# A change to a kernel

A Trainium2 kernel in raw Bass. Each change is traced through the code before it is run; then its result is given, and at the end why.

## The inputs

From the reference program:

~~~python
kernel_name = 'mk_xattn_ffn_d2_seqx_r4_55fe3f'
~~~

The reference program's inputs, by name, type and shape:

~~~text
x: float32 [4, 1024, 256]
ctx_1024: float32 [4, 64, 256]
mask_Bx1xSxS2_ik0: int32 [4, 1, 1024, 64]
L0_xattn_Wq: float32 [256, 256]
L0_xattn_bq: float32 [256]
L0_xattn_Wk: float32 [256, 256]
L0_xattn_bk: float32 [256]
L0_xattn_Wv: float32 [256, 256]
L0_xattn_bv: float32 [256]
L0_xattn_Wo: float32 [256, 256]
L0_xattn_bo: float32 [256]
L0_ffn_q_w: float32 [256, 256]
L0_ffn_k_w: float32 [256, 256]
L0_ffn_v_w: float32 [256, 256]
L0_ffn_out_w: float32 [256, 256]
L0_ffn_gate_w: float32 [256, 256]
L0_ffn_gate_b: float32 [256]
L0_ffn_scale_w: float32 [16, 16]
L0_ffn_n1_g: float32 [256]
L0_ffn_n1_b: float32 [256]
L0_ffn_n2_g: float32 [256]
L0_ffn_n2_b: float32 [256]
L0_ffn_moe_gate_w: float32 [256, 8]
L0_ffn_moe_gate_b: float32 [8]
L0_ffn_w1: float32 [8, 256, 512]
L0_ffn_b1: float32 [8, 512]
L0_ffn_ln_g: float32 [8, 512]
L0_ffn_ln_b: float32 [8, 512]
L0_ffn_w2: float32 [8, 512, 256]
L0_ffn_b2: float32 [8, 256]
L0_ffn_res_scale: float32 [8]
L1_xattn_Wq: float32 [256, 256]
L1_xattn_bq: float32 [256]
L1_xattn_Wk: float32 [256, 256]
L1_xattn_bk: float32 [256]
L1_xattn_Wv: float32 [256, 256]
L1_xattn_bv: float32 [256]
L1_xattn_Wo: float32 [256, 256]
L1_xattn_bo: float32 [256]
L1_ffn_Wg: float32 [8, 256]
L1_ffn_W1: float32 [8, 512, 256]
L1_ffn_W2: float32 [8, 256, 512]
L1_ffn_W3: float32 [8, 512, 256]
~~~

## The kernel

This version passes the check below. Parts that the changes do not touch are left out, as marked.

~~~python
import concourse.bass as bass
from concourse import mybir
from contextlib import ExitStack
fp32 = mybir.dt.float32
bf16 = mybir.dt.bfloat16
i32 = mybir.dt.int32
u32 = mybir.dt.uint32
ALU = mybir.AluOpType
ACT = mybir.ActivationFunctionType
X = mybir.AxisListType.X
ds = bass.ds
P = 128
B, S, D = 4, 1024, 256
SC = 64
H = 16
DK = D // H
HALVES = D // P
TOKENS = B * S
TILES = TOKENS // P
CT = 4
CW = CT * P
CHUNKS = TOKENS // CW
HH = H // HALVES
EPS = 1e-5
FILL = -2.0 ** 60
SCALE = 1.0 / DK ** 0.5
class Kit:
# ... lines 28 to 42 left out
    def sb(self, name, shape, dt=fp32):
        return self.ctx.enter_context(self.nc.sbuf_tensor(self.prefix + name, shape, dt))
    def ps(self, name, shape):
        return self.ctx.enter_context(self.nc.psum_tensor(self.prefix + name, shape, fp32))
    def sem(self, name):
        semaphore = self.ctx.enter_context(self.nc.semaphore(self.prefix + name))
        self.numbers.append(semaphore.num)
        return semaphore
def bc(ap, axis, shape):
    return ap.unsqueeze(axis).broadcast_to(shape)
def later(k, first):
    return not isinstance(k, int) or k >= first
# ... lines 55 to 59 left out
        self.w, self.loaded, self.issued = w, kit.sem("loaded"), False
# ... lines 61 to 74 left out
    ident, eps_pow, headmask = k_["ident"], k_["eps_pow"], k_["headmask"]
# ... lines 76 to 79 left out
        sb, ps, sem = kit.sb, kit.ps, kit.sem
# ... lines 81 to 89 left out
        stats, mv = sb("stats", [P, 2, CT, 6]), sb("mv", [P, 2, CT, 2])
        var, rstd = sb("var", [P, 2, CT]), sb("rstd", [P, 2, CT])
# ... lines 92 to 102 left out
        rows = ps("rows", [P, HALVES, CW])
# ... lines 104 to 107 left out
        stats_done, ln_stats, var_done, rstd_ready = sem("stats_done"), sem("ln_stats"), sem("var_done"), sem("rstd_ready")
# ... lines 109 to 146 left out
                def moments(c):
                    par = c % 2
                    if c == 1 and rest_loaded is not None:
                        dve.wait_ge(rest_loaded, 16)
                    for t in range(CT):
                        nc.vector.bn_stats(stats[:, par, t], x_sb[:, CT * c + t]).then_inc(stats_done, 1)
                    if c >= 2:
                        dve.wait_ge(xn_ready, CT * (c - 1))
                        dve.wait_ge(var_done, c - 1)
                    for t in range(CT):
                        dve.wait_ge(stats_done, CT * c + t + 1)
                        nc.vector.bn_aggr(mv[:, par, t], stats[:, par, t]).then_inc(ln_stats, 1)
# ... lines 159 to 178 left out
                def invert(c):
                    dve.wait_ge(den_psum, c + 1)
                    if c >= 1:
                        dve.wait_ge(spread_psum, c)
                    nc.vector.reciprocal(rden[:], front[:, 0, 0:P]).then_inc(rden_ready, 1)
# ... lines 184 to 504 left out
GH = 4
# ... lines 506 to 512 left out
        sb, ps, sem = kit.sb, kit.ps, kit.sem
# ... lines 514 to 517 left out
        stats, mv = sb("stats", [P, CT, 6]), sb("mv", [P, CT, 2])
        var, rstd = sb("var", [P, CT]), sb("rstd", [P, CT])
# ... lines 520 to 527 left out
        loaded, blk_made = sem("loaded"), sem("blk_made")
        stats_done, ln_stats, var_done, rstd_ready = sem("stats_done"), sem("ln_stats"), sem("var_done"), sem("rstd_ready")
# ... lines 530 to 537 left out
        def batches(eng, chunk, flags=False):
# ... lines 539 to 740 left out
def self_attention(nc, attn, ident, q_parts, k_parts, v_dram, m_dram, x_sb, n2_b):
# ... lines 742 to 765 left out
    with ExitStack() as ctx:
        kit = Kit(nc, ctx, "sa_")
        sb, ps, sem = kit.sb, kit.ps, kit.sem
# ... lines 769 to 795 left out
        with nc.Block() as block:
# ... lines 797 to 821 left out
                def body(g, turn, s, turn1, s1):
                    if g + 2 < GROUPS:
                        if g >= 1:
                            sp.wait_ge(pv_done, 2 * KT * g)
                        load(g + 2, (s + 2) % SETS, g == 0)
                    pass_max(2 * g + 1, s, 1)
                    if g + 1 < GROUPS:
                        pass_max(2 * g + 2, s1, 0)
# ... lines 830 to 917 left out
            def _(act):
# ... lines 919 to 922 left out
                def body(g, turn, s, turn1, s1):
                    for qc in range(2):
                        n = 2 * g + qc
                        for i in range(GH * KT):
# ... lines 927 to 930 left out
                            nc.scalar.activation(ex[kt % 2][:, head], bps[(2 * (2 * s + qc) + i) % 3][:], ACT.Exp,
                                                 scale=SCALE).then_inc(exp_done, 1)
# ... lines 933 to 938 left out
            def _(pe):
# ... lines 940 to 984 left out
                def body(g, turn, s, turn1, s1):
                    for qc in range(2):
                        n = 2 * g + qc
                        base, offset = first_use(n), 0
# ... lines 989 to 1021 left out
                groups(body)
# ... lines 1023 to 1028 stand in the diff
def attention_out(nc, src_sb, attn, ident, eps_pow, w, logits, top, topi, gathered_in, load_vectors):
    with ExitStack() as ctx:
        kit = Kit(nc, ctx, "ao_")
        sb, ps, sem = kit.sb, kit.ps, kit.sem
        turnstile = sem("turnstile")
        wg, wo = sb("wg", [P, HALVES, D]), sb("wo", [P, HALVES, D])
# ... lines 1035 to 1041 stand in the diff
        var, rstd = ([sb(f"{n}{i}", [P, CT]) for i in range(2)] for n in ("var", "rstd"))
# ... lines 1043 to 1049 stand in the diff
        stats_done, ln_stats, var_done, rstd_ready = sem("stats_done"), sem("ln_stats"), sem("var_done"), sem("rstd_ready")
        yn_ready, yg_ready, xr_ready = sem("yn_ready"), sem("yg_ready"), sem("xr_ready")
# ... lines 1052 to 1058 left out
        with nc.Block() as block:
            @block.sync
            def _(sp):
# ... lines 1062 to 1065 left out
                for dst, name in ((wo, "out_w"), (wr, "moe_gate_w")):
                    sp.dma_start(dst[:], whole(name)).then_inc(loaded, 16)
# ... lines 1068 to 1077 stand in the diff
                    par = c % 2
                    pool.wait_ge(ln_stats, CT * (c + 1))
                    if c >= 2:
                        pool.wait_ge(yn_ready, CT * (c - 1))
                    nc.gpsimd.tensor_tensor(var[par][:], mv[par][:, :, 1], eps_pow[:, 0], ALU.add).then_inc(var_done, 1)
                    pool.wait_ge(var_done, c + 1)
                    nc.gpsimd.tensor_tensor(rstd[par][:], var[par][:], eps_pow[:, 1], ALU.pow).then_inc(rstd_ready, 1)
                def scale(c):
                    par = c % 2
                    pool.wait_ge(yn_ready, CT * (c + 1))
                    nc.gpsimd.tensor_tensor(xr[par][:], xr[par][:], bc(n1g[:], 1, [P, CT, D]), ALU.mult).then_inc(yg_ready, 1)
# ... lines 1089 to 1094 stand in the diff
            def _(act):
                def evacuate_outT(c):
# ... lines 1097 to 1101 left out
                def gate(c):
                    act.wait_ge(gate_psum, c + 1)
                    for half in range(HALVES):
                        nc.scalar.activation(gps[:, half], gps[:, half], ACT.Tanh, bias=gbh[:, half:half + 1],
                                             scale=0.5).then_inc(th_ready, 1)
# ... lines 1107 to 1115 left out
            def _(dve):
# ... lines 1117 to 1130 left out
                def moments(c):
                    if c >= 2:
                        dve.wait_ge(yn_ready, CT * (c - 1))
                        dve.wait_ge(var_done, c - 1)
                    for t in range(CT):
                        if t % 2 == 0:
                            dve.wait_ge(y_ready, 2 * c + t // 2 + 1)
                        nc.vector.bn_stats(stats[c % 2][:, t], y[c % 2][:, t]).then_inc(stats_done, 1)
                    passed(dve, stats_done, CT * (c + 1), turnstile)
                    for t in range(CT):
                        nc.vector.bn_aggr(mv[c % 2][:, t], stats[c % 2][:, t]).then_inc(ln_stats, 1)
# ... lines 1142 to 1149 left out
                def route(c):
                    dve.wait_ge(lg_psum, c + 1)
                    nc.vector.tensor_tensor(logits[:, CT * c:CT * (c + 1), :],
                                            xps[:, 0, 0:CT * E8].rearrange("p (t e) -> p t e", t=CT),
                                            bc(br[:], 1, [P, CT, E8]), ALU.add).then_inc(lg_ready, 1)
                    dve.wait_ge(lg_ready, c + 1)
                    for t in range(CT * c, CT * (c + 1)):
                        nc.vector.max(out=top[:, t], in_=logits[:, t]).then_inc(top_done, 1)
                    for t in range(CT * c, CT * (c + 1)):
                        dve.wait_ge(top_done, t + 1)
                        nc.vector.max_index(out=topi[:, t], in_max=top[:, t], in_values=logits[:, t])
                nc.vector.memset(zero[:], 0.0).then_inc(zero_made, 1)
                dve.wait_ge(gate_loaded, 32)
                nc.vector.tensor_scalar(gbh[:], gb[:], 0.5, None, ALU.mult).then_inc(gbh_made, 1)
                steps((residual, 0), (moments, 0), (apply_gate, 1), (route, -2), (normalize, 0))
            @block.tensor
            def _(pe):
# ... lines 1167 to 1215 left out
def make_prefix(nc, kit, tri, ones):
    return dict(pre=kit.ps("prefix", [P, TILES * E8]), tot=kit.ps("totals", [P, TILES * E8]),
                tot_sb=kit.sb("tot_sb", [P, TILES, E8]), incl=kit.sb("incl", [P, TILES, E8]),
                one=kit.sb("one", [P, TILES]), tri=tri, ones=ones)
def prefix_products(nc, pe, pf, marks, done):
# ... lines 1221 to 1227 stand in the diff
        sb, sem = kit.sb, kit.sem
        turnstile = sem("turnstile")
        pf = make_prefix(nc, kit, tri, ones)
# ... lines 1231 to 1240 left out
        iota_made, step, marks_ready, products = sem("iota_made"), sem("step"), sem("marks_ready"), sem("products")
        delta_ready, exp_ready, slots_ready, scattered = sem("delta_ready"), sem("exp_ready"), sem("slots_ready"), sem("scattered")
        with nc.Block() as block:
# ... lines 1244 to 1247 left out
            def _(pool):
                nc.gpsimd.iota(iota8[:], [[1, E8]], base=0, channel_multiplier=0,
                               allow_small_or_imprecise_dtypes=True).then_inc(iota_made, 1)
# ... lines 1251 to 1260 stand in the diff
                act.wait_ge(delta_ready, 1)
                nc.scalar.activation(delta[:], delta[:], ACT.Exp).then_inc(exp_ready, 1)
# ... lines 1263 to 1267 left out
            def _(dve):
# ... lines 1269 to 1298 left out
                nc.vector.tensor_copy(slot_i[:], slot[:]).then_inc(slots_ready, 1)
                link(nc.vector.tensor_tensor(past[:], bc(iotam[:], 2, [1, MT, E8]), bc(end[0:1, :], 1, [1, MT, E8]), ALU.is_ge))
                link(nc.vector.tensor_reduce(texp[:], past[:], axis=X, op=ALU.add))
                link(nc.vector.tensor_scalar(tile_expert[:], texp[:], float(E8 - 1), None, ALU.min))
                dve.wait_ge(exp_ready, 1)
                link(nc.vector.tensor_scalar(total[:], delta[:], 1.0, None, ALU.add))
# ... lines 1305 to 1317 stand in the diff
        stats, mv = sb("stats", [P, 2, 6]), sb("mv", [P, 2, 2])
        var, rstd = sb("var", [P, 2]), sb("rstd", [P, 2])
# ... lines 1320 to 1323 left out
        yps = [ps(f"yps{i}", [P, F1]) for i in range(2)]
        x_loaded = [sem(f"x_loaded{i}") for i in range(U)]
# ... lines 1326 to 1342 stand in the diff
            @block.sync
            def _(sp):
                def load(k, j):
# ... lines 1346 to 1352 stand in the diff
                for k in range(AHEAD):
                    load(k, k)
                turns(sp, body)
                for i in range(U):
                    sp.wait_ge(y_stored[i], 16 * len(range(i, MT, U)))
            @block.tensor
# ... lines 1359 to 1365 stand in the diff
                                                   ident[:])
                    last.then_inc(xT_psum, 1)
# ... lines 1368 to 1374 stand in the diff
                                                start=(half == 0), stop=(half == HALVES - 1))
                    last.then_inc(h_psum, 1)
                def body(k, turn, j, ahead):
# ... lines 1378 to 1389 stand in the diff
                def outputs(k, j):
                    e = expert(pe, k)
                    pe.wait_ge(hT_ready, k + 1)
                    pe.wait_ge(y_ready, k + 1)
                    for f in range(FK):
                        last = nc.tensor.matmul(yps[j % 2][:, 0:D], hT[j % 2][:, f], ew["w2"][:, f, ds(e, 1), :],
# ... lines 1396 to 1398 left out
                for k in range(AHEAD):
                    transpose_x(k, 0, k)
                    hidden(k, k)
                turns(pe, body)
                outputs(MT - 1, (MT - 1) % U)
            @block.scalar
# ... lines 1405 to 1429 stand in the diff
                for k in range(AHEAD):
# ... lines 1431 to 1438 stand in the diff
                    dve.wait_ge(h_psum, k + 1)
                    nc.vector.tensor_tensor(hb[j][:], hps[j % 2][:], ew["b1"][:, ds(e, 1), :].rearrange("p o f -> p (o f)"),
                                            ALU.add).then_inc(hb_ready, 1)
                    dve.wait_ge(hb_ready, k + 1)
                    nc.vector.bn_stats(stats[:, j % 2], hb[j][:]).then_inc(stats_done, 1)
                    passed(dve, stats_done, k + 1, turnstile)
                    nc.vector.bn_aggr(mv[:, j % 2], stats[:, j % 2]).then_inc(ln_stats, 1)
                def apply_norm(k, j):
                    dve.wait_ge(rstd_ready, k + 1)
                    nc.vector.tensor_scalar(hb[j][:], hb[j][:], mv[:, j % 2, 0:1], rstd[:, j % 2:j % 2 + 1], ALU.subtract,
                                            ALU.mult).then_inc(hn_ready, 1)
                def finish(k, j):
                    e = expert(dve, k)
                    dve.wait_ge(y_psum, k + 1)
                    dve.wait_ge(xb_ready, k + 3)
# ... lines 1454 to 1462 stand in the diff
                dve.wait_ge(ew["b_loaded"], ew["b_count"])
                nc.vector.tensor_tensor(ew["b2"][:], ew["b2"][:], bc(ew["rs"][:], 2, [P, E8, D]), ALU.mult).then_inc(ew["b2_scaled"], 1)
                dve.wait_ge(ew["b2_scaled"], 1)
                nc.vector.memset(var[:], 0.0).then_inc(xb_ready, 2)
                nc.vector.memset(rstd[:], 0.0).then_inc(y_ready, 2)
                for k in range(AHEAD):
# ... lines 1469 to 1474 left out
            def _(pool):
                def make_rstd(k, j):
                    par = slice(j % 2, j % 2 + 1)
                    pool.wait_ge(ln_stats, k + 1)
                    nc.gpsimd.tensor_tensor(var[:, par], mv[:, j % 2, 1:2], eps_pow[:, 0, 0:1], ALU.add).then_inc(var_done, 1)
                    pool.wait_ge(var_done, k + 1)
                    nc.gpsimd.tensor_tensor(rstd[:, par], var[:, par], eps_pow[:, 1, 0:1], ALU.pow).then_inc(rstd_ready, 1)
# ... lines 1482 to 1496 stand in the diff
                add_b2(0, 0, 0)
# ... lines 1498 to 1583 stand in the diff
                trif=sb("trif", [P, P]), tri=sb("tri", [P, P], bf16), ones=sb("ones", [P, P], bf16))
def make_constants(nc, kit, k, load):
    made = kit.sem("constants_made")
    with nc.Block() as block:
# ... lines 1588 to 1591 left out
        def _(pool):
# ... lines 1593 to 1605 left out
            link(nc.gpsimd.affine_select(out=k["headmask"][:], in_=k["headmask"][:], compare_op=ALU.is_ge, fill=0.0,
                                         base=DK - 1, pattern=[[DK, HH]], channel_multiplier=-1))
# ... lines 1608 to 1610 left out
            link(nc.gpsimd.tensor_copy(k["tri"][:], k["trif"][:]))
            link(nc.gpsimd.memset(k["ones"][:], 1.0))
def load_inputs(sp, kit, x_sb, x, context):
# ... lines 1614 to 1619 left out
    sp.dma_start(x_sb[:, CT:], tiles[:, CT:]).then_inc(rest_loaded, 16)
# ... lines 1621 to 1623 left out
def self_attention_moe(nc, kit, x_sb, k, w, make_next_context, next_layer):
    q_parts = nc.dram_tensor("q_parts", (2, GROUPS, GH, AROWS, S), bf16, kind="Internal").ap()
# ... lines 1626 to 1638 stand in the diff
        logits, top = own.sb("logits", [P, TILES, E8]), own.sb("top", [P, TILES, E8])
        topi = own.sb("topi", [P, TILES, E8], u32)
        ew = dict(b1=own.sb("b1", [P, E8, F1]), b2=own.sb("b2", [P, E8, D]), rs=own.sb("rs", [P, E8]),
                  g=own.sb("g", [P, FK, E8]), bt=own.sb("bt", [P, FK, E8]), b_loaded=own.sem("b_loaded"), b2_scaled=own.sem("b2_scaled"))
# ... lines 1643 to 1656 left out
        with ExitStack() as ctx2:
            ek = Kit(nc, ctx2, "ew_")
            ew.update(w1=ek.sb("w1", [P, HALVES, E8, F1]), w2=ek.sb("w2", [P, FK, E8, D]), w_loaded=ek.sem("w_loaded"))
            def load_weights(sp):
                next_context.issue(sp)
                loads = [(ew["w1"][:, half], w["w1"][:, half * P:(half + 1) * P, :].rearrange("e p f -> p e f"))
# ... lines 1663 to 1672 stand in the diff
NV = 5
def token_scores(nc, x_sb, ident, eps_pow, w, sc, sc_rows, xn_dram, out):
    with ExitStack() as ctx:
        kit = Kit(nc, ctx, "ts_")
        sb, ps, sem = kit.sb, kit.ps, kit.sem
        turnstile = sem("turnstile")
        wg = sb("wg", [P, HALVES, E8])
        stats, mv = [sb(f"stats{i}", [P, CT, 6]) for i in range(2)], [sb(f"mv{i}", [P, CT, 2]) for i in range(2)]
        var, rstd = sb("var", [P, 2, CT]), sb("rstd", [P, 2, CT])
# ... lines 1682 to 1687 left out
        loaded, x_stored = sem("loaded"), sem("x_stored")
        xn_stored, spread = [sem(f"xn_stored{i}") for i in range(2)], sem("spread")
        stats_done, ln_stats, var_done, rstd_ready = sem("stats_done"), sem("ln_stats"), sem("var_done"), sem("rstd_ready")
# ... lines 1691 to 1696 left out
        with nc.Block() as block:
            @block.sync
            def _(sp):
# ... lines 1700 to 1702 left out
                def body(i, par, c, more):
                    sp.wait_ge(xn_ready, CT * (c + 1))
                    sp.dma_start(xv[:, ds(CT * c, CT), :], xn[par][:]).then_inc(xn_stored[par], 16)
                    if c >= 1:
                        spread_scores(c - 1)
# ... lines 1708 to 1719 left out
            def _(dve):
                def moments(c, par):
                    if later(c, 2):
                        dve.wait_ge(xn_ready, CT * (c - 1))
                    for t in range(CT):
                        nc.vector.bn_stats(stats[par][:, t], x_sb[:, ds(CT * c + t, 1), :]).then_inc(stats_done, 1)
                    passed(dve, stats_done, CT * (c + 1), turnstile)
                    for t in range(CT):
                        nc.vector.bn_aggr(mv[par][:, t], stats[par][:, t]).then_inc(ln_stats, 1)
                def body(i, par, c, more):
                    if more:
                        moments(c + 1, 1 - par)
                    dve.wait_ge(rstd_ready, c + 1)
                    dve.wait_ge(ln_stats, CT * (c + 1))
                    if later(c, 2):
                        dve.wait_ge(xn_stored[par], 16 * i)
                        dve.wait_ge(xnT_psum, c - 1)
                    for t in range(CT):
                        nc.vector.tensor_scalar(xn[par][:, t], x_sb[:, ds(CT * c + t, 1), :], mv[par][:, t, 0:1],
                                                rstd[:, par, t:t + 1], ALU.subtract, ALU.mult).then_inc(xn_ready, 1)
# ... lines 1740 to 1742 left out
            def _(pool):
                def body(i, par, c, more):
                    pool.wait_ge(ln_stats, CT * (c + 1))
                    nc.gpsimd.tensor_tensor(var[:, par], mv[par][:, :, 1], eps_pow[:, 0], ALU.add).then_inc(var_done, 1)
                    pool.wait_ge(var_done, c + 1)
                    nc.gpsimd.tensor_tensor(rstd[:, par], var[:, par], eps_pow[:, 1], ALU.pow).then_inc(rstd_ready, 1)
                turns(pool, body)
            @block.scalar
            def _(act):
# ... lines 1752 to 1757 left out
                def body(i, par, c, more):
                    act.wait_ge(xnT_psum, c + 1)
                    nc.scalar.activation(xnT[par][:], tps[par][:], ACT.Copy).then_inc(xnT_ready, 1)
                    if later(c, 1):
                        evacuate_scores(c - 1, 1 - par)
# ... lines 1763 to 1778 left out
                def body(i, par, c, more):
                    pe.wait_ge(xn_ready, CT * (c + 1))
                    for t in range(CT):
                        for half in range(HALVES):
                            last = nc.tensor.transpose(tps[par][:, half, t * P:(t + 1) * P],
                                                       xn[par][:, t, half * P:(half + 1) * P], ident[:])
                    last.then_inc(xnT_psum, 1)
                    if later(c, 1):
                        scores(c - 1, 1 - par)
# ... lines 1788 to 1790 left out
def choose_tokens(nc, k, sc, sc_rows, idx, wt, load_experts, gather):
    STEPS, TRIED, EARLY = 15, 3, 3
# ... lines 1793 to 1795 left out
        sb, sem = kit.sb, kit.sem
# ... lines 1797 to 1799 left out
        digits, shift, tries = (sb(n, [P, STEPS, TRIED], i32) for n in ("digits", "shift", "tries"))
        lane, same = sb("lane", [P, P], i32), sb("same", [P, P], bf16)
# ... lines 1802 to 1907 left out
                nc.tensor.transpose(thr, keys[:], k["ident"][0:E8, 0:E8]).then_inc(thr_psum, 1)
                pe.wait_ge(marked, 2)
                nc.tensor.matmul(tot[:], k["ones"][:], marks[:].rearrange("p m e t -> p (m e t)"), start=True, stop=True)
# ... lines 1911 to 1962 left out
                        note(nc.vector.tensor_tensor(trineg[:], k["tri"][:], k["ones"][:], ALU.subtract))
                    if i == 2:
                        link(nc.vector.memset(place[:], 0.0))
                        note(nc.vector.tensor_copy(place[:, 3 * LOW:4 * LOW], k["ident"][0:LOW, 0:LOW]))
# ... lines 1967 to 2021 left out
        sb, ps, sem = kit.sb, kit.ps, kit.sem
        w1, w3, w2 = weights
        xg, first_gathered, gathered, gather = gathers
# ... lines 2025 to 2033 left out
        scattered = sem("scattered")
        xT_psum, xT_ready, h1_psum, h3_psum, silu_ready, h_ready = (sem("xT_psum"), sem("xT_ready"), sem("h1_psum"),
                                                                    sem("h3_psum"), sem("silu_ready"), sem("h_ready"))
        y_psum, y_ready, warm_set = sem("y_psum"), sem("y_ready"), sem("warm_set")
# ... lines 2038 to 2149 left out
        own = Kit(nc, ctx, "tc_")
# ... lines 2151 to 2156 left out
        xg = [own.sb(f"xg{e}", [P, CAPT, D]) for e in range(4)]
        first_gathered = [own.sem(f"first_gathered{a}") for a in range(CAPT)]
        gathered = [own.sem(f"gathered{i}") for i in range(3)]
        def gather(pool, e):
            for a in range(CAPT):
                pool.indirect_dma_start(out=xg[e % 4][:, a, :], out_offset=None, in_=xn_dram,
                                        in_offset=bass.IndirectOffsetOnAxis(ap=idx[:, e, a:a + 1], axis=0)
                                        ).then_inc(first_gathered[a] if e == 0 else gathered[e % 3], 16)
# ... lines 2165 to 2177 left out
        x_sb = kit.sb("x", [P, TILES, D])
# ... lines 2179 to 2188 left out
def kernel(**inputs):
# ... lines 2190 to 2219 left out
    for name, array in arrays.items():
        array = np.ascontiguousarray(array)
        feeds["in_" + name] = array
        aps[name] = nc.dram_tensor("in_" + name, array.shape, mybir.dt.from_np(array.dtype), kind="ExternalInput").ap()
# ... lines 2224 to 2227 left out
~~~

## The check

Each version is built for the chip and then run in the instruction-level simulator with its race detector on. The run must end, and the outputs must be finite and agree with the reference within bounds. A version can fail by a data race, a semaphore race, a deadlock, NaN or inf, wrong values, a read of memory that it has not written, or a refusal by the build. The simulator fills memory that was never written with NaN and refuses most reads of bytes that still belong to an earlier tile.

## Change 1, to the kernel above

~~~diff
--- before.py
+++ after.py
@@ -1023,6 +1023,7 @@
                 weigh_values(UNITS - 1, KT - 1, (GROUPS - 1) % SETS, (GROUPS - 1) // SETS)
                 transpose_out(UNITS, out_use(UNITS), out_use(UNITS) % 2)
 E8 = 8
+ROW = D + 8
 MT = TILES + E8 - 1
 F1 = 512
 FK = F1 // P
@@ -1035,7 +1036,7 @@
         wr, br = sb("wr", [P, HALVES, E8]), sb("br", [P, E8])
         gb, n1g, n1b = sb("gb", [P, HALVES]), sb("n1g", [P, D]), sb("n1b", [P, D])
         gbh = sb("gbh", [P, HALVES])
-        zero = sb("zero", [P, D])
+        zero, spare = sb("zero", [P, D]), sb("spare", [P, MT, ROW - D], i32)
         outT, ogT = ([sb(f"{n}{i}", [P, HALVES, CW]) for i in range(2)] for n in ("outT", "ogT"))
         y, xr = ([sb(f"{n}{i}", [P, CT, D]) for i in range(2)] for n in ("y", "xr"))
         stats, mv = ([sb(f"{n}{i}", [P, CT, k]) for i in range(2)] for n, k in (("stats", 6), ("mv", 2)))
@@ -1043,7 +1044,7 @@
         xrT = sb("xrT", [P, HALVES, CW])
         tps, gps, yps, xps = (ps(n, [P, HALVES, CW]) for n in ("tps", "gps", "yps", "xps"))
         gate_loaded, loaded, cleared = sem("gate_loaded"), sem("loaded"), sem("cleared")
-        zero_made, gbh_made = sem("zero_made"), sem("gbh_made")
+        zero_made, spare_made, gbh_made = sem("zero_made"), sem("spare_made"), sem("gbh_made")
         outT_psum, outT_ready = sem("outT_psum"), sem("outT_ready")
         gate_psum, th_ready, og_ready, y_psum, y_ready = (sem("gate_psum"), sem("th_ready"), sem("og_ready"),
                                                           sem("y_psum"), sem("y_ready"))
@@ -1068,10 +1069,12 @@
                 for dst, name in ((br, "moe_gate_b"), (n1g, "n1_g"), (n1b, "n1_b")):
                     sp.dma_start(dst[:], w[name].partition_broadcast(P)).then_inc(loaded, 16)
                 load_vectors(sp)
+                rows = gathered_in.rearrange("(k p) d -> p k d", p=P)
                 sp.wait_ge(zero_made, 1)
-                sp.dma_start(gathered_in.rearrange("(k p) d -> p k d", p=P),
-                             bc(zero[:], 1, [P, MT, D])).then_inc(cleared, 16)
-                sp.wait_ge(cleared, 16)
+                sp.dma_start(rows[:, :, 0:D], bc(zero[:], 1, [P, MT, D])).then_inc(cleared, 16)
+                sp.wait_ge(spare_made, 1)
+                sp.dma_start(rows[:, :, D:ROW], spare[:].bitcast(fp32)).then_inc(cleared, 16)
+                sp.wait_ge(cleared, 32)
             @block.gpsimd
             def _(pool):
                 def invert(c):
@@ -1089,6 +1092,7 @@
                     pool.wait_ge(yg_ready, c + 1)
                     nc.gpsimd.tensor_tensor(src_sb[:, CT * c:CT * (c + 1)], xr[par][:], bc(n1b[:], 1, [P, CT, D]),
                                             ALU.add).then_inc(xr_ready, 1)
+                nc.gpsimd.iota(spare[:], [[P, MT], [0, ROW - D]], base=TOKENS, channel_multiplier=1).then_inc(spare_made, 1)
                 pool.wait_ge(loaded, 16 * 5)
                 steps((invert, 0), (scale, 0))
             @block.scalar
@@ -1221,7 +1225,7 @@
     nc.tensor.matmul(pf["pre"][:], pf["tri"][:], marks[:].rearrange("p t e -> p (t e)"), start=True, stop=True)
     nc.tensor.matmul(pf["tot"][:], pf["ones"][:], marks[:].rearrange("p t e -> p (t e)"), start=True,
                      stop=True).then_inc(done, 1)
-def route_tokens(nc, w, src_sb, logits, top, topi, tri, ones, wsum, slot_i, tile_expert, gathered_in,
+def route_tokens(nc, w, src_rows, logits, top, topi, tri, ones, wsum, slot_i, tile_expert, gathered_in,
                  load_weights):
     with ExitStack() as ctx:
         kit = Kit(nc, ctx, "rt_")
@@ -1251,10 +1255,14 @@
                 pool.wait_ge(iota_made, 1)
                 nc.gpsimd.iota(iotam[:], [[1, MT]], base=0, channel_multiplier=0,
                                allow_small_or_imprecise_dtypes=True).then_inc(iota_made, 1)
+                pool.wait_ge(iota_made, 2)
+                nc.gpsimd.iota(src_rows[:, :, D:ROW].bitcast(i32), [[P, TILES], [0, ROW - D]], base=0, channel_multiplier=1
+                               ).then_inc(iota_made, 1)
+                pool.wait_ge(iota_made, 3)
                 pool.wait_ge(slots_ready, 1)
                 for t in range(TILES):
                     pool.indirect_dma_start(out=gathered_in, out_offset=bass.IndirectOffsetOnAxis(ap=slot_i[:, t:t + 1], axis=0),
-                                            in_=src_sb[:, t, :], in_offset=None).then_inc(scattered, 16)
+                                            in_=src_rows[:, t, :], in_offset=None).then_inc(scattered, 16)
                 pool.wait_ge(scattered, 16 * TILES)
             @block.scalar
             def _(act):
@@ -1305,13 +1313,14 @@
                 link(nc.vector.reciprocal(total[:], total[:]))
                 link(nc.vector.tensor_tensor(delta[:], delta[:], total[:], ALU.mult))
                 link(nc.vector.tensor_tensor(wsum[:], delta[:], total[:], ALU.add))
-def expert_tiles(nc, ident, eps_pow, w, ew, spent, tile_expert, gathered_in, gathered_out):
+def expert_tiles(nc, ident, eps_pow, w, ew, tile_expert, gathered_in, moe_out):
     U, AHEAD = 4, 3
     with ExitStack() as ctx:
         kit = Kit(nc, ctx, "ex_")
         sb, ps, sem = kit.sb, kit.ps, kit.sem
         turnstile = sem("turnstile")
-        xg = [b[:].rearrange("p t e -> p (t e)") for b in spent] + [sb(f"xg{i}", [P, D]) for i in range(len(spent), U)]
+        xg = [sb(f"xg{i}", [P, ROW]) for i in range(U)]
+        token = [sb(f"token{i}", [P, 1], i32) for i in range(U)]
         xb = [sb(f"xb{i}", [P, D]) for i in range(U)]
         xT = [sb(f"xT{i}", [P, HALVES, P]) for i in range(2)]
         hb = [sb(f"hb{i}", [P, F1]) for i in range(U)]
@@ -1326,17 +1335,13 @@
         y_stored = [sem(f"y_stored{i}") for i in range(U)]
         xT_psum, xT_ready, h_psum, hb_ready, stats_done, ln_stats = (sem("xT_psum"), sem("xT_ready"), sem("h_psum"),
                                                                      sem("hb_ready"), sem("stats_done"), sem("ln_stats"))
+        token_kept = sem("token_kept")
         var_done, rstd_ready, hn_ready = sem("var_done"), sem("rstd_ready"), sem("hn_ready")
         hT_psum, hT_ready, y_psum, xb_ready, y_ready = (sem("hT_psum"), sem("hT_ready"), sem("y_psum"), sem("xb_ready"),
                                                         sem("y_ready"))
         def turns(eng, body):
-            for j in range(U):
-                body(j, 0, j, True)
-            with eng.Fori(1, MT // U) as i:
-                for j in range(U):
-                    body(i * U + j, i, j, True)
-            for k in range(MT // U * U, MT):
-                body(k, k // U, k % U, False)
+            for k in range(MT):
+                body(k, k // U, k % U, k + AHEAD < MT)
         def expert(eng, k):
             return eng.value_load(tile_expert[0:1, ds(k, 1)], min_val=0, max_val=E8 - 1)
         with nc.Block() as block:
@@ -1346,7 +1351,7 @@
                     sp.dma_start(xg[j][:], gathered_in[ds(P * k, P), :]).then_inc(x_loaded[j], 16)
                 def body(k, turn, j, ahead):
                     if ahead:
-                        if later(k, 1):
+                        if k >= 1:
                             passed(sp, xb_ready, k + 2, turnstile)
                             passed(sp, xT_psum, k, turnstile)
                         load(k + AHEAD, (j + AHEAD) % U)
@@ -1359,7 +1364,7 @@
             def _(pe):
                 def transpose_x(k, turn, j):
                     pe.wait_ge(x_loaded[j], 16 * (turn + 1))
-                    if later(k, 2):
+                    if k >= 2:
                         pe.wait_ge(xT_ready, k - 1)
                     for half in range(HALVES):
                         last = nc.tensor.transpose(xps[j % 2][:, half * P:(half + 1) * P], xg[j][:, half * P:(half + 1) * P],
@@ -1368,7 +1373,7 @@
                 def hidden(k, j):
                     e = expert(pe, k)
                     pe.wait_ge(xT_ready, k + 1)
-                    if later(k, 2):
+                    if k >= 2:
                         pe.wait_ge(hb_ready, k - 1)
                     for half in range(HALVES):
                         last = nc.tensor.matmul(hps[j % 2][:], xT[j % 2][:, half], ew["w1"][:, half, ds(e, 1), :],
@@ -1378,12 +1383,12 @@
                     if ahead:
                         transpose_x(k + AHEAD, turn + (j + AHEAD) // U, (j + AHEAD) % U)
                     pe.wait_ge(hn_ready, k + 1)
-                    if later(k, 2):
+                    if k >= 2:
                         pe.wait_ge(hT_ready, k - 1)
                     for f in range(FK):
                         last = nc.tensor.transpose(tps[j % 2][:, f * P:(f + 1) * P], hb[j][:, f * P:(f + 1) * P], ident[:])
                     last.then_inc(hT_psum, 1)
-                    if later(k, 1):
+                    if k >= 1:
                         outputs(k - 1, (j - 1) % U)
                     if ahead:
                         hidden(k + AHEAD, (j + AHEAD) % U)
@@ -1405,25 +1410,20 @@
             def _(act):
                 def evacuate_xT(k, j):
                     act.wait_ge(xT_psum, k + 1)
-                    if later(k, 2):
+                    if k >= 2:
                         act.wait_ge(h_psum, k - 1)
                     nc.scalar.activation(xT[j % 2][:].rearrange("p k t -> p (k t)"), xps[j % 2][:, 0:D],
                                          ACT.Copy).then_inc(xT_ready, 1)
                 def gelu(k, j):
                     e = expert(act, k)
                     act.wait_ge(hT_psum, k + 1)
-                    if later(k, 2):
+                    if k >= 2:
                         act.wait_ge(y_psum, k - 1)
                     for f in range(FK):
                         last = nc.scalar.activation(hT[j % 2][:, f], tps[j % 2][:, f * P:(f + 1) * P], ACT.Gelu,
                                                     bias=ew["bt"][:, f, ds(e, 1)], scale=ew["g"][:, f, ds(e, 1)])
                     last.then_inc(hT_ready, 1)
-                def store(k, j):
-                    act.wait_ge(y_ready, k + 3)
-                    act.dma_start(gathered_out[ds(P * k, P), :], xb[j][:]).then_inc(y_stored[j], 16)
                 def body(k, turn, j, ahead):
-                    if later(k, 2):
-                        store(k - 2, (j - 2) % U)
                     if ahead:
                         evacuate_xT(k + AHEAD, (j + AHEAD) % U)
                     gelu(k, j)
@@ -1431,8 +1431,6 @@
                     evacuate_xT(k, k)
                 act.wait_ge(ew["b_loaded"], ew["b_count"])
                 turns(act, body)
-                for k in range(MT - 2, MT):
-                    store(k, k % U)
             @block.vector
             def _(dve):
                 def add_b1(k, j, e):
@@ -1454,9 +1452,9 @@
                     nc.vector.scalar_tensor_tensor(out=xb[j][:], in0=yps[j % 2][:, 0:D], scalar=ew["rs"][:, ds(e, 1)],
                                                    in1=xb[j][:], op0=ALU.mult, op1=ALU.add).then_inc(y_ready, 1)
                 def body(k, turn, j, ahead):
-                    if later(k, 1):
+                    if k >= 1:
                         finish(k - 1, (j - 1) % U)
-                    if not isinstance(k, int) or k + AHEAD - 1 < MT:
+                    if k + AHEAD - 1 < MT:
                         apply_norm(k + AHEAD - 1, (j + AHEAD - 1) % U)
                     if ahead:
                         add_b1(k + AHEAD, (j + AHEAD) % U, expert(dve, k + AHEAD))
@@ -1482,15 +1480,23 @@
                 def add_b2(k, turn, j):
                     e = expert(pool, k)
                     pool.wait_ge(x_loaded[j], 16 * (turn + 1))
-                    if later(k, U):
+                    if k >= U:
                         pool.wait_ge(y_stored[j], 16 * turn)
-                    nc.gpsimd.tensor_tensor(xb[j][:], xg[j][:], ew["b2"][:, ds(e, 1), :].rearrange("p o f -> p (o f)"),
+                    nc.gpsimd.tensor_copy(token[j][:], xg[j][:, D:D + 1].bitcast(i32)).then_inc(token_kept, 1)
+                    pool.wait_ge(token_kept, k + 1)
+                    nc.gpsimd.tensor_tensor(xb[j][:], xg[j][:, 0:D], ew["b2"][:, ds(e, 1), :].rearrange("p o f -> p (o f)"),
                                             ALU.add).then_inc(xb_ready, 1)
                 def body(k, turn, j, ahead):
-                    if not isinstance(k, int) or k + 1 < MT:
+                    if k + 1 < MT:
                         add_b2(k + 1, turn + (j + 1) // U, (j + 1) % U)
                     if ahead:
                         make_rstd(k + AHEAD, (j + AHEAD) % U)
+                    if k >= 2:
+                        scatter(k - 2, (j - 2) % U)
+                def scatter(k, j):
+                    pool.wait_ge(y_ready, k + 3)
+                    pool.indirect_dma_start(out=moe_out, out_offset=bass.IndirectOffsetOnAxis(ap=token[j][:, 0:1], axis=0),
+                                            in_=xb[j][:], in_offset=None).then_inc(y_stored[j], 16)
                 pool.wait_ge(ew["b2_scaled"], 1)
                 pool.wait_ge(y_ready, 2)
                 pool.wait_ge(xb_ready, 2)
@@ -1498,86 +1504,100 @@
                 for k in range(AHEAD):
                     make_rstd(k, k)
                 turns(pool, body)
-def combine_experts(nc, x_sb, src_sb, eps_pow, w, wsum, slot_i, gathered_out):
+                for k in range(MT - 2, MT):
+                    scatter(k, k % U)
+def combine_experts(nc, x_sb, src_sb, eps_pow, w, wsum, moe_out):
+    BUFFERS = 4
     with ExitStack() as ctx:
         kit = Kit(nc, ctx, "co_")
         sb, sem = kit.sb, kit.sem
         n2g = sb("n2g", [P, D])
         yg = sb("yg", [P, TILES, D])
-        z = [sb(f"z{i}", [P, CT, D]) for i in range(2)]
-        stats, mv = sb("stats", [P, CT, 6]), sb("mv", [P, CT, 2])
-        var, rstd, shift = sb("var", [P, CT]), sb("rstd", [P, CT]), sb("shift", [P, CT])
+        z = [sb(f"z{i}", [P, CT, D]) for i in range(BUFFERS)]
+        stats, mv = ([sb(f"{n}{i}", [P, CT, k]) for i in range(2)] for n, k in (("stats", 6), ("mv", 2)))
+        var, rstd, shift = ([sb(f"{n}{i}", [P, CT]) for i in range(2)] for n in ("var", "rstd", "shift"))
         loaded, z_ready, stats_done, ln_stats = sem("loaded"), sem("z_ready"), sem("stats_done"), sem("ln_stats")
-        gathered = [sem(f"gathered{c}") for c in range(CHUNKS)]
-        var_done, rstd_ready, zn_ready, zg_ready, x_done = (sem("var_done"), sem("rstd_ready"), sem("zn_ready"),
-                                                                      sem("zg_ready"), sem("x_done"))
-        shift_ready = sem("shift_ready")
+        y_loaded = [sem(f"y_loaded{c}") for c in range(CHUNKS)]
+        var_done, rstd_ready, shift_ready = sem("var_done"), sem("rstd_ready"), sem("shift_ready")
+        zn_ready, zg_ready, x_done = sem("zn_ready"), sem("zg_ready"), sem("x_done")
         with nc.Block() as block:
             @block.sync
             def _(sp):
-                sp.dma_start(n2g[:], w["n2_g"].partition_broadcast(P)).then_inc(loaded, 16)
+                for c in range(CHUNKS):
+                    sp.dma_start(yg[:, CT * c:CT * (c + 1)], moe_out[CW * c:CW * (c + 1)].rearrange("(t p) d -> p t d", p=P)
+                                 ).then_inc(y_loaded[c], 16)
+                    if c == 1:
+                        sp.dma_start(n2g[:], w["n2_g"].partition_broadcast(P)).then_inc(loaded, 16)
             @block.gpsimd
             def _(pool):
-                def gather(c):
-                    for t in range(CT * c, CT * (c + 1)):
-                        pool.indirect_dma_start(out=yg[:, t, :], out_offset=None, in_=gathered_out,
-                                                in_offset=bass.IndirectOffsetOnAxis(ap=slot_i[:, t:t + 1], axis=0)
-                                                ).then_inc(gathered[c], 16)
-                gather(0)
-                gather(1)
+                def invert(c):
+                    par = c % 2
+                    pool.wait_ge(ln_stats, CT * (c + 1))
+                    nc.gpsimd.tensor_tensor(var[par][:], mv[par][:, :, 1], eps_pow[:, 0], ALU.add).then_inc(var_done, 1)
+                    pool.wait_ge(var_done, c + 1)
+                    if c >= 2:
+                        pool.wait_ge(zn_ready, CT * (c - 1))
+                    nc.gpsimd.tensor_tensor(rstd[par][:], var[par][:], eps_pow[:, 1], ALU.pow).then_inc(rstd_ready, 1)
+                def scale(c):
+                    zs = z[c % BUFFERS]
+                    pool.wait_ge(zn_ready, CT * (c + 1))
+                    nc.gpsimd.tensor_tensor(zs[:], zs[:], bc(n2g[:], 1, [P, CT, D]), ALU.mult).then_inc(zg_ready, 1)
+                invert(0)
+                pool.wait_ge(loaded, 16)
                 for c in range(CHUNKS):
-                    pool.wait_ge(ln_stats, CT * (c + 1))
-                    nc.gpsimd.tensor_tensor(var[:], mv[:, :, 1], eps_pow[:, 0], ALU.add).then_inc(var_done, 1)
-                    pool.wait_ge(var_done, c + 1)
-                    if c >= 1:
-                        pool.wait_ge(zn_ready, CT * c)
-                    nc.gpsimd.tensor_tensor(rstd[:], var[:], eps_pow[:, 1], ALU.pow).then_inc(rstd_ready, 1)
-                    if c + 2 < CHUNKS:
-                        gather(c + 2)
+                    if c + 1 < CHUNKS:
+                        invert(c + 1)
+                    scale(c)
             @block.scalar
             def _(act):
                 for c in range(CHUNKS):
+                    zs, par = z[c % BUFFERS], c % 2
                     act.wait_ge(shift_ready, c + 1)
                     act.wait_ge(rstd_ready, c + 1)
                     act.wait_ge(z_ready, CT * (c + 1))
                     for t in range(CT):
-                        nc.scalar.activation(z[c % 2][:, t], z[c % 2][:, t], ACT.Identity, bias=shift[:, t:t + 1],
-                                             scale=rstd[:, t:t + 1]).then_inc(zn_ready, 1)
+                        nc.scalar.activation(zs[:, t], zs[:, t], ACT.Identity, bias=shift[par][:, t:t + 1],
+                                             scale=rstd[par][:, t:t + 1]).then_inc(zn_ready, 1)
             @block.vector
             def _(dve):
                 def moments(c):
-                    dve.wait_ge(gathered[c], 16 * CT)
-                    if c >= 2:
-                        dve.wait_ge(x_done, c - 1)
-                    for t in range(CT):
-                        nc.vector.scalar_tensor_tensor(out=z[c % 2][:, t], in0=yg[:, CT * c + t],
+                    zs, par = z[c % BUFFERS], c % 2
+                    dve.wait_ge(y_loaded[c], 16)
+                    for t in range(CT):
+                        nc.vector.scalar_tensor_tensor(out=zs[:, t], in0=yg[:, CT * c + t],
                                                        scalar=wsum[:, CT * c + t:CT * c + t + 1], in1=src_sb[:, CT * c + t],
                                                        op0=ALU.mult, op1=ALU.add).then_inc(z_ready, 1)
                     for t in range(CT):
                         dve.wait_ge(z_ready, CT * c + t + 1)
-                        nc.vector.bn_stats(stats[:, t], z[c % 2][:, t]).then_inc(stats_done, 1)
+                        nc.vector.bn_stats(stats[par][:, t], zs[:, t]).then_inc(stats_done, 1)
+                    if c >= 2:
+                        dve.wait_ge(var_done, c - 1)
                     for t in range(CT):
                         dve.wait_ge(stats_done, CT * c + t + 1)
-                        nc.vector.bn_aggr(mv[:, t], stats[:, t]).then_inc(ln_stats, 1)
+                        nc.vector.bn_aggr(mv[par][:, t], stats[par][:, t]).then_inc(ln_stats, 1)
+                def make_shift(c):
+                    par = c % 2
+                    dve.wait_ge(rstd_ready, c + 1)
+                    dve.wait_ge(ln_stats, CT * (c + 1))
+                    if c >= 2:
+                        dve.wait_ge(zn_ready, CT * (c - 1))
+                    nc.vector.scalar_tensor_tensor(out=shift[par][:], in0=mv[par][:, :, 0], scalar=-1.0, in1=rstd[par][:],
+                                                   op0=ALU.mult, op1=ALU.mult).then_inc(shift_ready, 1)
+                    dve.wait_ge(shift_ready, c + 1)
                 def finish(c):
                     xs = x_sb[:, CT * c:CT * (c + 1), :]
-                    dve.wait_ge(zn_ready, CT * (c + 1))
-                    nc.vector.tensor_tensor(z[c % 2][:], z[c % 2][:], bc(n2g[:], 1, [P, CT, D]), ALU.mult).then_inc(zg_ready, 1)
                     dve.wait_ge(zg_ready, c + 1)
-                    nc.vector.tensor_tensor(xs, xs, z[c % 2][:], ALU.add).then_inc(x_done, 1)
-                dve.wait_ge(loaded, 16)
+                    nc.vector.tensor_tensor(xs, xs, z[c % BUFFERS][:], ALU.add).then_inc(x_done, 1)
+                    dve.wait_ge(x_done, c + 1)
                 moments(0)
+                moments(1)
                 for c in range(CHUNKS):
-                    dve.wait_ge(rstd_ready, c + 1)
-                    dve.wait_ge(ln_stats, CT * (c + 1))
+                    make_shift(c)
+                    if c + 2 < CHUNKS:
+                        moments(c + 2)
                     if c >= 1:
-                        dve.wait_ge(zn_ready, CT * c)
-                    nc.vector.scalar_tensor_tensor(out=shift[:], in0=mv[:, :, 0], scalar=-1.0, in1=rstd[:], op0=ALU.mult,
-                                                   op1=ALU.mult).then_inc(shift_ready, 1)
-                    if c + 1 < CHUNKS:
-                        dve.wait_ge(shift_ready, c + 1)
-                        moments(c + 1)
-                    finish(c)
+                        finish(c - 1)
+                finish(CHUNKS - 1)
 def allocate_constants(kit):
     sb = kit.sb
     return dict(ident=sb("ident", [P, P]), eps_pow=sb("eps_pow", [P, 2, CT]), headmask=sb("headmask", [P, HH]),
@@ -1626,13 +1646,14 @@
     k_parts = nc.dram_tensor("k_parts", (2, GROUPS, GH, AROWS, S), bf16, kind="Internal").ap()
     v_dram = nc.dram_tensor("v_groups", (GROUPS, P, KT, GH * VW), fp32, kind="Internal").ap()
     m_dram = nc.dram_tensor("neg_maxima", (UNITS, MROWS, GH * CT, P), bf16, kind="Internal").ap()
-    gathered_in = nc.dram_tensor("expert_in", (MT * P, D), fp32, kind="Internal").ap()
-    gathered_out = nc.dram_tensor("expert_out", (MT * P, D), fp32, kind="Internal").ap()
+    gathered_in = nc.dram_tensor("expert_in", (MT * P, ROW), fp32, kind="Internal").ap()
+    moe_out = nc.dram_tensor("moe_out", (TOKENS + MT * P, D), fp32, kind="Internal").ap()
     ident, eps_pow = k["ident"], k["eps_pow"]
     w = dict(w, headmask=k["headmask"])
     with ExitStack() as ctx:
         own = Kit(nc, ctx, "sm_")
-        src_sb = own.sb("src", [P, TILES, D])
+        src_rows = own.sb("src", [P, TILES, ROW])
+        src_sb = src_rows[:, :, 0:D]
         self_projections(nc, x_sb, src_sb, ident, eps_pow, w, q_parts, k_parts, v_dram)
         wsum, slot_i = own.sb("wsum", [P, TILES]), own.sb("slot_i", [P, TILES], i32)
         tile_expert = own.sb("tile_expert", [1, MT], i32)
@@ -1663,10 +1684,10 @@
                          for half in range(HALVES)]
                 loads += [(ew["w2"][:, f], w["w2"][:, f * P:(f + 1) * P, :].rearrange("e p d -> p e d")) for f in range(FK)]
                 ew["w_count"] = issue(sp, loads, ew["w_loaded"])
-            route_tokens(nc, w, src_sb, logits, top, topi, k["tri"], k["ones"], wsum, slot_i, tile_expert, gathered_in,
+            route_tokens(nc, w, src_rows, logits, top, topi, k["tri"], k["ones"], wsum, slot_i, tile_expert, gathered_in,
                          load_weights)
-            expert_tiles(nc, ident, eps_pow, w, ew, (logits, top), tile_expert, gathered_in, gathered_out)
-        combine_experts(nc, x_sb, src_sb, eps_pow, w, wsum, slot_i, gathered_out)
+            expert_tiles(nc, ident, eps_pow, w, ew, tile_expert, gathered_in, moe_out)
+        combine_experts(nc, x_sb, src_sb, eps_pow, w, wsum, moe_out)
         next_layer(next_context)
 CAP = TOKENS // E8
 CAPT = CAP // P
~~~

### Trace

1. The diff in order.
   - `ROW = D + 8` = 264.
   - attention_out gains `spare` [P, 39, 8] i32 and semaphore `spare_made`. The clear of `gathered_in` becomes two DMAs on `cleared` (wait 32), and a Pool iota fills `spare`.
   - route_tokens takes `src_rows`, adds a third iota on `iota_made`, and scatters 264-wide rows.
   - expert_tiles gets its own `xg` [P, ROW], `token`, `token_kept`, an unrolled `turns`, and a Pool `scatter` into `moe_out` in place of the ACT `store`.
   - combine_experts reads `moe_out` by plain DMA, with four `z` buffers, two-deep statistics, and the gain multiply on Pool.
   - self_attention_moe has wider DRAM rows, `moe_out` of 4096 + 39·128 rows, and `src_sb = src_rows[:, :, 0:D]`.

2. Is every byte of `gathered_in` written before it is read? `rows[:, :, 0:D]` takes zeros and `rows[:, :, D:ROW]` takes `spare`; together they cover 264 columns of 39·128 rows. SP waits `cleared` at 32, the full count of both DMAs, so sharing one semaphore hides nothing. `spare[p,k,r]` = 4096 + 128k + p, written after no earlier reader and awaited through `spare_made`. Covered.

3. Do the token numbers match the later read? The route iota gives `src_rows[p,t,D+r]` = 128t + p. combine loads `moe_out[CW * c:...]` as `(t p) d -> p t d`, that is row 512c + 128t + p for local t, the same number. Padding rows keep 4096 + 128k + p, at most 9087, and `moe_out` has 9088 rows. Real ids and padding ids are disjoint and each appears once, given the one slot per token that `slot_i` holds. The skill's warning on repeated scatter indices is therefore not met. All rows 0..4095 that combine reads are written.

4. Do the ids survive as bits? `bitcast` is 4 bytes to 4 bytes, the DMAs are fp32 to fp32 without a cast, and the Pool `tensor_copy` is i32 to i32 with values below 2^24. TensorE transposes only columns 0..255 of `xg`, and the add uses `xg[j][:, 0:D]`, so the id bits never enter arithmetic as floats.

5. Route ordering: iota into `src_rows[:, :, D:ROW]` increments `iota_made` to 3, and `pool.wait_ge(iota_made, 3)` stands before the scatters. Columns D.. are disjoint from `src_sb`. A DVE wait on 2 in an unseen line would still be met by the first two increments, since Pool waits for 2 before issuing the third.

6. Does unrolling alter a trip? Old: k = 0..35 ahead, 36..38 not. New: `k + AHEAD < MT` means k ≤ 35. The `turn` and `j` values agree. `apply_norm` runs for k+2 < 39 as before. `expert` with an integer k remains a `value_load`; there are now 39 calls for each user in place of a shared loop body. How registers are kept for them is not printed, so that stays a residual build risk.

7. Slot reuse of `token[j]` and `xb[j]`. For k = 4, `add_b2` waits `y_stored[0]` ≥ 16, which is scatter(0); for k = 38 (j = 2, turn 9) it waits 144, the scatters of 2, 6, …, 34. Both the copy into `token` and the add into `xb` follow that wait. Does the scatter see its token? Pool waits `token_kept` at k+1 before the add. It sees its `xb` through `y_ready` at k+3, where the memset gave 2 and finish(0..k) give k+1. SP's final wait covers every scatter before the block ends, so combine's loads are ordered after them.

8. Reuse of `xg`: load(k+3) overwrites slot (k-1)%4 after `xb_ready` reaches k+2, meaning add_b2(0..k-1) plus the 2. The token copy of k-1 finished before that add, by the `token_kept` wait. The transposes are covered by `xT_psum` at k.

9. Can Pool's new scatter wait block the pipeline? In body(k) Pool runs add_b2(k+1), make_rstd(k+3), scatter(k-2). scatter(k-2) needs finish(k-2), in DVE body(k-1). make_rstd(k+3) has already needed add_b1(k+3), which DVE issues later, in body(k). add_b2(k+1) needs scatter(k-3), issued in Pool body(k-1). Trip k = 4: add_b2(5) needs scatter(1), issued in body(3). Tail k = 36: scatter(34) needs finish(34) in DVE body(35), whose outputs(34) is in PE body(35); PE there needs only hn_ready 36, already fed by make_rstd(35). The last two scatters wait for 40 and 41, the counts the removed `store` used. No cycle appears.

10. combine buffers. moments(c+2) overwrites `z[(c+2)%4]`, last used by chunk c-2. finish(c-2) ran in DVE iteration c-1 and ends with `dve.wait_ge(x_done, ...)`, so the missing wait inside moments is replaced. `stats[par]`: make_shift(c) waits `ln_stats` at 4(c+1) before moments(c+2) writes. `mv[par]`: bn_aggr(c) waits `var_done` at c-1, and the earlier shift ended with a `shift_ready` wait. `var[par]`: could add(c) overtake pow(c-2)? add(c) waits for ln_stats of moments(c), which follows make_shift(c-2) and its `rstd_ready` wait. `rstd` and `shift` rewrites wait `zn_ready` at 4(c-1), and ACT's read of `shift` implies the DVE read of `rstd` is over.

11. In-place work on `z`: ACT overwrites it after `rstd_ready`, which follows bn_aggr and the `stats_done` waits on bn_stats. Pool scales after `zn_ready` at 4(c+1). DVE adds after `zg_ready`. `n2g` is waited for through `loaded`, once, before the first scale.

12. combine progress. Pool: invert(0), then invert(c+1), scale(c). DVE: moments 0 and 1, then make_shift(c), moments(c+2), finish(c-1). At c = 0: make_shift(0) needs invert(0), moments(2) needs var_done 1. At c = 1: make_shift(1) needs invert(1), finish(0) needs scale(0), which needs ACT(0); all are issued. At c = 4: invert(5) needs moments(5), from DVE iteration 3, and zn of chunk 3. At the last, c = 7 skips invert and moments, and finish(7) follows scale(7). No circular wait.

13. Space. src grows by 1024 B, xg by 4·1056 − 2·1024 = 2176 B, and `token` by four small tensors; `spare` is 1248 B. combine's extra 8 KiB of `z` comes after the 64 KiB of `w1` and `w2` is released. The total with unseen tensors cannot be formed. Any left-out flattening of `src_sb` is also not visible.

14. Weighing: the riskiest new access is the scatter through `token[j]` out of `xb[j]`, closed by `pool.wait_ge(y_stored[j], 16 * turn)` against reuse and by `token_kept` and `y_ready` against early reading. No printed line leads to a failure. What is left is build refusal from space or registers. The forecast is a pass.

Verdict before the run: it passes the check (chance of passing: 77 in 100).

### Result

The version passed the check. It also gave the right result on a Trainium2 chip.

## Why change 1 passed

A near version failed with a data race:

~~~text
RaceCondition: Single-core race (core 0)
WRITE(moe_out) without proper synchronization with prior op WRITE(moe_out) that updates ex_y_stored3 to 144, but this WRITE only waited on ex_y_stored3 >= 128. Both are SDMA packets (numbered per (queue, engine) ring, over the whole run, in the order their producers registered them): prior is packet #67 on SWDGE queue 0 (qPoolDynamic) engine 8; current is packet #68 on SWDGE queue 0 (qPoolDynamic) engine 8: same ring (engine 8), but no packet from #67 up to (not including) #68 carries DMB or WB, and a bit on the later packet itself orders nothing before it. Remedy: DMB or WB on the earlier pac [cut]
[cut]
~~~

From that version to this one (the hunks that bear on the fault; 12 others are left out):

~~~diff
--- before.py
+++ after.py
@@ -1037,5 +1037,5 @@
         gb, n1g, n1b = sb("gb", [P, HALVES]), sb("n1g", [P, D]), sb("n1b", [P, D])
         gbh = sb("gbh", [P, HALVES])
-        zero = sb("zero", [P, ROW])
+        zero, spare = sb("zero", [P, D]), sb("spare", [P, MT, ROW - D], i32)
         outT, ogT = ([sb(f"{n}{i}", [P, HALVES, CW]) for i in range(2)] for n in ("outT", "ogT"))
         y, xr = ([sb(f"{n}{i}", [P, CT, D]) for i in range(2)] for n in ("y", "xr"))
@@ -1070,8 +1070,10 @@
                     sp.dma_start(dst[:], w[name].partition_broadcast(P)).then_inc(loaded, 16)
                 load_vectors(sp)
-                sp.wait_ge(zero_made, 2)
-                sp.dma_start(gathered_in.rearrange("(k p) d -> p k d", p=P),
-                             bc(zero[:], 1, [P, MT, ROW])).then_inc(cleared, 16)
-                sp.wait_ge(cleared, 16)
+                rows = gathered_in.rearrange("(k p) d -> p k d", p=P)
+                sp.wait_ge(zero_made, 1)
+                sp.dma_start(rows[:, :, 0:D], bc(zero[:], 1, [P, MT, D])).then_inc(cleared, 16)
+                sp.wait_ge(spare_made, 1)
+                sp.dma_start(rows[:, :, D:ROW], spare[:].bitcast(fp32)).then_inc(cleared, 16)
+                sp.wait_ge(cleared, 32)
             @block.gpsimd
             def _(pool):
@@ -1091,6 +1093,5 @@
                     nc.gpsimd.tensor_tensor(src_sb[:, CT * c:CT * (c + 1)], xr[par][:], bc(n1b[:], 1, [P, CT, D]),
                                             ALU.add).then_inc(xr_ready, 1)
-                nc.gpsimd.iota(zero[:, D:ROW].bitcast(i32), [[0, ROW - D]], base=TOKENS, channel_multiplier=1
-                               ).then_inc(zero_made, 1)
+                nc.gpsimd.iota(spare[:], [[P, MT], [0, ROW - D]], base=TOKENS, channel_multiplier=1).then_inc(spare_made, 1)
                 pool.wait_ge(loaded, 16 * 5)
                 steps((invert, 0), (scale, 0))
@@ -1652,5 +1648,5 @@
     m_dram = nc.dram_tensor("neg_maxima", (UNITS, MROWS, GH * CT, P), bf16, kind="Internal").ap()
     gathered_in = nc.dram_tensor("expert_in", (MT * P, ROW), fp32, kind="Internal").ap()
-    moe_out = nc.dram_tensor("moe_out", (TOKENS + P, D), fp32, kind="Internal").ap()
+    moe_out = nc.dram_tensor("moe_out", (TOKENS + MT * P, D), fp32, kind="Internal").ap()
     ident, eps_pow = k["ident"], k["eps_pow"]
     w = dict(w, headmask=k["headmask"])
~~~

It could most easily have broken in the scatters into `moe_out`. `scatter(k, j)` waits for `y_ready`, and a slot is reused only after the scatter four tiles earlier. In the loop `add_b2(k + 1)` waits for `scatter(k - 3)` just before `scatter(k - 2)` is issued, which orders neighbours up to `scatter(35)`. No such wait follows `add_b2(38)`, so scatters 35 to 38 may be in flight together, and only disjoint rows keep those safe.

`nc.gpsimd.iota(spare[:], [[P, MT], [0, ROW - D]], base=TOKENS, channel_multiplier=1)` gives padding row p of tile k the id 4096 + 128k + p. The largest is 9087, inside the 9088 rows of `(TOKENS + MT * P, D)`. Real tokens use 0 to 4095.

The near version filled `zero[:, D:ROW]` with 4096 + p and broadcast it over all tiles, into `TOKENS + P` rows. Padding at the same p in two tiles then wrote one row. Its message names a write that brings `ex_y_stored3` to 144: the ninth use of slot 3, `scatter(35)`. Pool had waited only for 128, in `add_b2(35)`. The second write is likely `scatter(36)`; the message does not name it.

The rule comes from the message and the skill's DMA page: the same ring does not order two writes; a completion wait does. After `add_b2(38)` the unrolled tail gives no such wait. The colliding rows are never read by `combine_experts`, so harm on a chip is doubtful; not run.

The trace in hindsight. The forecast was right. Step 3 decided it: 9087, 9088 and "Real ids and padding ids are disjoint and each appears once" recount correctly. The skill warning it cites covers repeats within one DMA; the trace did not say that disjointness must also replace order between the last four scatters, and step 14 ranked slot reuse instead.

Step 9 is false in "PE there needs only hn_ready 36": body(35) has `ahead` true, so PE also waits `x_loaded[2]` at 160, `xT_ready` at 37 and 39, `hb_ready` at 37, `hT_ready` at 34 and 35, and `y_ready` at 35. The finding of no cycle stands.

Steps 5, 6 and 13 left unseen waits, registers and space open; the pass settles them for this build.

To carry over. When per-tile stores become indirect scatters into one shared tensor, check that destination rows, padding included, differ across all scatters that may be in flight together, not only within one DMA; otherwise put a completion wait or an explicit Pool drain between them.
